# A change to a kernel

A Trainium2 kernel in raw Bass. Each change is traced through the code before it is run; then its result is given, and at the end why.

## The inputs

From the reference program:

~~~python
kernel_name = 'mk_seq_postln_d4_jaxref_r8_c8ce41'
~~~

The reference program's inputs, by name, type and shape:

~~~text
L0_attn_x: float32 [4, 512, 128]
L0_attn_QK: float32 [128, 128]
L0_attn_VO: float32 [128, 128]
L0_ffn_w1_w: float32 [512, 128]
L0_ffn_w1_s: float32 [512]
L0_ffn_w2_w: float32 [512, 128]
L0_ffn_w2_s: float32 [512]
L0_ffn_h1_w: float32 [512, 512]
L0_ffn_h1_s: float32 [512]
L0_ffn_h2_w: float32 [512, 512]
L0_ffn_h2_s: float32 [512]
L0_ffn_w3_w: float32 [128, 512]
L0_ffn_w3_s: float32 [128]
L1_attn_Wq: float32 [1024, 128]
L1_attn_Wk: float32 [256, 128]
L1_attn_Wv: float32 [256, 128]
L1_attn_Wo: float32 [128, 1024]
L1_ffn_fast_b: float32 [16, 16]
L1_ffn_w_fc: float32 [512, 128]
L1_ffn_w_proj: float32 [128, 512]
L1_ffn_u: float32 [512, 16]
L1_ffn_v: float32 [16, 128]
L1_ffn_gate: float32 []
L2_attn_W_attn: float32 [3072, 128]
L2_attn_b_attn: float32 [3072]
L2_attn_W_proj: float32 [128, 1024]
L2_attn_b_proj: float32 [128]
L2_ffn_Wg: float32 [128, 8]
L2_ffn_bg: float32 [8]
L2_ffn_W1: float32 [8, 128, 512]
L2_ffn_W2: float32 [8, 512, 128]
L2_ffn_W3: float32 [8, 128, 512]
L3_attn_Wq: float32 [128, 1024]
L3_attn_bq: float32 [1024]
L3_attn_Wk: float32 [128, 1024]
L3_attn_bk: float32 [1024]
L3_attn_Wv: float32 [128, 1024]
L3_attn_bv: float32 [1024]
L3_attn_Wo: float32 [1024, 128]
L3_attn_bo: float32 [128]
L3_ffn_router_W: float32 [128, 8]
L3_ffn_router_b: float32 [8]
L3_ffn_W1: float32 [8, 128, 512]
L3_ffn_b1: float32 [8, 512]
L3_ffn_W2: float32 [8, 512, 128]
L3_ffn_b2: float32 [8, 128]
~~~

## The kernel

This version passes the check below. Parts that the changes do not touch are left out, as marked.

~~~python
from collections import namedtuple
from contextlib import ExitStack
import numpy as np
import concourse.bass as bass
from concourse import mybir
FP32 = mybir.dt.float32
ALU = mybir.AluOpType
ACT = mybir.ActivationFunctionType
AX = mybir.AxisListType
P = 128
BATCH, T = 4, 512
NT = T // P
HID = 512
NM = HID // P
HD = 64
NH = 16
NPAIR = NH // 2
NKV = 4
NE = 8
RANK = 16
EPS = 1e-5
NEG = -1.0e38
BIG = 3.0e38
KEEP = max(1, int(T * 0.2)) - 1
ROUND = 12582912.0
SLOT = 3 * HID
NSLOT = 3
KB = 4
OWN = 8
CHUNK = 3 * 512
Chunk = namedtuple("Chunk", "half first_query ragged pieces cols")
def score_chunks():
    def pack(half, first_query, ragged, keys, starts):
        at, out = 0, []
        for k in starts:
            w = HD // 2 - first_query - (k % (HD // 2) if ragged else 0)
            out.append((k, keys, w, at))
            at += keys * NH * w
        assert at <= CHUNK
        return Chunk(half, first_query, ragged, out, at)
# ... lines 41 to 44 left out
def transformer(nc, inp, out, last_stage=8):
    ctx = ExitStack()
    with ctx:
        def sb(name, cols, rows=P):
            return ctx.enter_context(nc.sbuf_tensor(name, [rows, cols], FP32))
        sems = []
        def sem(name):
            s = ctx.enter_context(nc.semaphore(name))
            sems.append(s)
            return s
        ident = sb("ident", P)
# ... lines 56 to 95 left out
        AR, LENT = 24576, 2 * HID + 2 * NM * HID + NM * P
        arena = sb("arena", AR + LENT)
        top = [AR]
        def take(cols):
            a = arena[:, top[0]:top[0] + cols]
            top[0] += cols
            assert top[0] <= AR + LENT, top[0]
            return a
# ... lines 104 to 107 left out
        top[0] = 0
# ... lines 109 to 112 left out
        PRG = [take(2 * T) for _ in range(4)]
        PR = [PRG[j // 2][:, j % 2 * T:(j % 2 + 1) * T] for j in range(NT)]
        start = top[0]
        OT = take(T)
        QT = take(T)
        PT0 = take(NT * T)
        RB = take(T)
        RS = take(T)
        top[0] = start
        V = take(NT * NH * HD)
        QA = take(NPAIR * T)
        KA = take(NPAIR * T)
        PT = [take(2 * T) for _ in range(2)]
        BM = take(NT * T)
        SC = arena[:, 4 * NH * NT:4 * NH * NT + NT * T]
        KP = take(T)
        TK = take(16)
        assert top[0] <= AR
        top[0] = 0
        HA = take(NM * T)
        HB = take(NM * T)
        TMP = [take(T) for _ in range(2)]
        XS = [take(T) for _ in range(2)]
        HR = [take(T) for _ in range(3)]
        GT = take(T)
        L = take(NT * NE)
# ... lines 139 to 141 left out
        EX = take(NT * NE)
        G = take(NT * NE)
        sm = take(8 * NT)
        top[0] = 0
        Q3 = [take(NH * HD) for _ in range(2)]
        K3 = [take(NH * HD) for _ in range(2)]
        PMX = take(NH * HD)
        PMN = take(NH * HD)
        KH = take(NH * HD)
        QN = take(NH * HD // 2)
        RD = take(NH * HD // 2)
        AT = [take(NH * HD) for _ in range(2)]
        NB = take(NH * OWN)
        D3 = [take(CHUNK) for _ in range(5)]
        W3 = [take(CHUNK) for _ in range(2)]
        EA = take(HD * NH * OWN)
        top[0] = 0
        lat = take(HID)
        absw = take(HID)
        qw = take(HID)
        rows = take(16)
        uT = take(HID)
        vv = take(P)
        fbT = take(RANK)
        T1 = take(P)
        gate = take(1)
        psum = ctx.enter_context(nc.psum_tensor("psum", [P, 8, 512], FP32))
        psS = [psum[:, 0, :], psum[:, 1, :]]
        psT = psum[:, 2, :]
        psO = psum[:, 3, :]
        psR = [psum[:, j, 0:P] for j in (2, 5, 6, 7)]
        psN = psum[:, 4:6, :].rearrange("p a n -> p (a n)")
        def tiles(a, n=P):
            return a.rearrange("p (a n) -> p a n", n=n)
        early, rect, late = score_chunks()
        chunks = early + rect + late
        ffn0_weights = [(w1_0, inp["L0_ffn_w1_w"]), (w2_0, inp["L0_ffn_w2_w"])]
        ffn0_weights += [(tiles(w, HID), inp[f"L0_ffn_{name}_w"].rearrange("(k p) n -> p k n", p=P))
                         for w, name in zip(wh_0, ("h1", "h2"))]
        ffn0_weights += [(tiles(w3_0), inp["L0_ffn_w3_w"].rearrange("(k p) n -> p k n", p=P))]
        consts = sem("consts")
        small_in = sem("small_in")
        quant_in = sem("quant_in")
# ... lines 185 to 193 left out
        with nc.Block() as block:
            @block.sync
            def _(sp):
                sp.dma_start(uT[0:RANK, :], inp["L1_ffn_u"]).then_inc(small_in, 16)
                sp.dma_start(vv[0:RANK, :], inp["L1_ffn_v"]).then_inc(small_in, 16)
                sp.dma_start(fbT[0:RANK, 0:RANK], inp["L1_ffn_fast_b"]).then_inc(small_in, 16)
                sp.dma_start(gate, inp["L1_ffn_gate"].partition_broadcast(P)).then_inc(small_in, 16)
                for m in range(NM + 1):
                    if m > 0:
                        sp.wait_ge(q_ready, m)
                    if m < NM:
                        sp.dma_start(lat[:, 0:P], inp["L1_ffn_w_fc"][m * P:(m + 1) * P, :]).then_inc(quant_in, 16)
                    else:
                        sp.dma_start(lat, inp["L1_ffn_w_proj"]).then_inc(quant_in, 16)
            @block.scalar
            def _(act):
                def load(dst, src):
                    act.dma_start(dst, src).then_inc(weights_in, 16)
                    n_w[0] += 16
                load(wqk0[:], inp["L0_attn_QK"])
                load(wvo0[:], inp["L0_attn_VO"])
                for dst, src in ffn0_weights:
                    load(dst, src)
                for j, name in enumerate(("w1", "w2", "h1", "h2")):
                    load(s_0[:, j * NM:(j + 1) * NM], inp[f"L0_ffn_{name}_s"])
                load(s_0[:, 4 * NM:4 * NM + 1], inp["L0_ffn_w3_s"])
                load(wq1[:], inp["L1_attn_Wq"])
                for half in range(2):
                    load(tiles(wk1[:])[:, :, half * HD:(half + 1) * HD],
                         inp["L1_attn_Wk"].rearrange("d (k c) -> d k c", c=HD))
                load(wv1[:], inp["L1_attn_Wv"])
                load(tiles(wo1[:]), inp["L1_attn_Wo"].rearrange("(k p) n -> p k n", p=P))
                load(wa2[:], inp["L2_attn_W_attn"])
                load(tiles(wo2[:]), inp["L2_attn_W_proj"].rearrange("(k p) n -> p k n", p=P))
                load(ba2[:], inp["L2_attn_b_attn"])
                load(bp2[:], inp["L2_attn_b_proj"])
                load(wg2[:], inp["L2_ffn_Wg"])
                load(bg2[:], inp["L2_ffn_bg"].partition_broadcast(P))
                load(wq3[:], inp["L3_attn_Wq"])
                load(wk3[:], inp["L3_attn_Wk"])
                load(wv3[:], inp["L3_attn_Wv"])
                load(tiles(wo3[:]), inp["L3_attn_Wo"].rearrange("(k p) n -> p k n", p=P))
                load(bqkv3[0:1, :], inp["L3_attn_bq"].rearrange("(o n) -> o n", o=1))
                load(bqkv3[32:33, :], inp["L3_attn_bk"].rearrange("(o n) -> o n", o=1))
                load(bqkv3[64:65, :], inp["L3_attn_bv"].rearrange("(o n) -> o n", o=1))
                load(bo3[:], inp["L3_attn_bo"])
                load(wg3[:], inp["L3_ffn_router_W"])
                load(bg3[:], inp["L3_ffn_router_b"].partition_broadcast(P))
                load(b1_3[:], inp["L3_ffn_b1"])
                load(b2_3[0:NE, :], inp["L3_ffn_b2"])
                act.wait_ge(weights_in, n_w[0])
            @block.gpsimd
            def _(pool):
                nc.gpsimd.memset(ident[:], 0.0).then_inc(consts, 1)
                nc.gpsimd.memset(ustrict[:], 1.0).then_inc(consts, 1)
                nc.gpsimd.memset(ones[:], 1.0).then_inc(consts, 1)
                nc.gpsimd.memset(cmask[:], 0.0).then_inc(consts, 1)
                nc.gpsimd.memset(mhalf[:], -0.5).then_inc(consts, 1)
                for e in range(NE):
                    nc.gpsimd.memset(prio[:, e:e + 1], float(NE - e)).then_inc(consts, 1)
                for f in first:
                    nc.gpsimd.memset(f[:], 0.0).then_inc(consts, 1)
                pool.wait_ge(consts, 7 + NE)
                for f, far in zip(first, (-BIG, BIG)):
                    nc.gpsimd.memset(f[:].rearrange("p (h c) -> p h c", h=NH)[:, :, 0], far).then_inc(consts, 1)
                nc.gpsimd.affine_select(out=ident[:], in_=ident[:], compare_op=ALU.not_equal, fill=1.0,
                                        base=0, pattern=[[-1, P]], channel_multiplier=1).then_inc(consts, 1)
                nc.gpsimd.affine_select(out=ustrict[:], in_=ustrict[:], compare_op=ALU.is_gt, fill=0.0,
                                        base=0, pattern=[[1, P]], channel_multiplier=-1).then_inc(consts, 1)
                nc.gpsimd.affine_select(out=cmask[:, T:T + P], in_=cmask[:, T:T + P], compare_op=ALU.is_ge,
                                        fill=NEG, base=0, pattern=[[-1, P]], channel_multiplier=1).then_inc(consts, 1)
            @block.vector
            def _(dve):
                n = [0]
                def then(ins):
                    n[0] += 1
                    ins.then_inc(q_dve, 1)
                    dve.wait_ge(q_dve, n[0])
                for m in range(NM + 1):
                    cols = P if m < NM else HID
                    dve.wait_ge(quant_in, 16 * (m + 1))
                    if m > 0:
                        dve.wait_ge(q_pe, m)
                    w, a, q = lat[:, 0:cols], absw[:, 0:cols], qw[:, 0:cols]
                    then(nc.vector.tensor_scalar(a, w, -1.0, None, ALU.mult))
                    then(nc.vector.tensor_tensor(a, a, w, ALU.max))
                    then(nc.vector.tensor_reduce(rows[:, 0:1], a, AX.X, ALU.add))
                    then(nc.vector.tensor_scalar(rows[:, 1:2], rows[:, 0:1], 1.0 / cols, 1e-5, ALU.mult, ALU.max))
                    then(nc.vector.reciprocal(rows[:, 2:3], rows[:, 1:2]))
                    then(nc.vector.tensor_scalar(q, w, rows[:, 2:3], 2.0, ALU.mult, ALU.min))
                    then(nc.vector.tensor_scalar(q, q, -2.0, ROUND, ALU.max, ALU.add))
                    then(nc.vector.tensor_scalar(q, q, -ROUND, 1.0, ALU.add, ALU.min))
                    then(nc.vector.tensor_scalar(q, q, -1.0, None, ALU.max))
                    then(nc.vector.tensor_tensor(a, q, w, ALU.subtract))
                    then(nc.vector.tensor_tensor(a, a, w, ALU.add))
                    nc.vector.tensor_scalar(q, a, rows[:, 1:2], None, ALU.mult).then_inc(q_ready, 1)
                dve.wait_ge(small_in, 64)
                dve.wait_ge(lr_pe, 1)
                nc.vector.tensor_copy(T1[0:RANK, :], psT[0:RANK, 0:P]).then_inc(lr_sb, 1)
                dve.wait_ge(lr_pe, 2)
                then(nc.vector.tensor_scalar(absw, psS[1], gate, None, ALU.mult))
                dve.wait_ge(q_pe, NM + 1)
                nc.vector.tensor_tensor(wfc[:], absw, psS[0], ALU.add).then_inc(q_out, 1)
                nc.vector.tensor_copy(wpj[:], psO).then_inc(q_out, 1)
                dve.wait_ge(fold_pe, 1)
                nc.vector.tensor_tensor(bo2[:], bp2[:], psN[:, 0:1], ALU.add).then_inc(q_out, 1)
            @block.tensor
            def _(pe):
                pe.wait_ge(consts, 12 + NE)
                for m in range(NM + 1):
                    pe.wait_ge(q_ready, m + 1)
                    if m < NM:
                        last = nc.tensor.transpose(psS[0][:, m * P:(m + 1) * P], qw[:, 0:P], ident[:])
                    else:
                        for j in range(NM):
                            last = nc.tensor.transpose(psO[:, j * P:(j + 1) * P], qw[:, j * P:(j + 1) * P], ident[:])
                    last.then_inc(q_pe, 1)
                pe.wait_ge(small_in, 64)
                nc.tensor.matmul(psT[0:RANK, 0:P], fbT[0:RANK, 0:RANK], vv[0:RANK, :],
                                 start=True, stop=True).then_inc(lr_pe, 1)
                pe.wait_ge(lr_sb, 1)
                nc.tensor.matmul(psS[1], T1[0:RANK, :], uT[0:RANK, :], start=True, stop=True).then_inc(lr_pe, 1)
                pe.wait_ge(weights_in, n_w[0])
                for p in range(NPAIR):
                    last = nc.tensor.matmul(psN[:, 0:1], wo2[:, p * P:(p + 1) * P], ba2[:, 2 * NPAIR + p:2 * NPAIR + p + 1],
                                     start=p == 0, stop=p == NPAIR - 1)
                last.then_inc(fold_pe, 1)
# ... lines 321 to 324 left out
        def norm_sems(name):
            return {k: sem(f"{name}_{k}") for k in ("res", "resT", "stat", "aggr", "veps", "rstd", "x", "xps", "xT")}
        def attn_sems(name):
            return {k: sem(f"{name}_{k}") for k in (
                "q", "q_sb", "scores", "masked", "negmax", "probs", "xt", "pt", "pv", "rinv", "spread", "r", "r_sb", "OT",
                "proj")}
        def heads_sems(name):
            return {k: sem(f"{name}_{k}") for k in (
                "filled", "moved", "scores", "masked", "negmax", "probs", "rinv", "scaled", "xt", "pt", "pt_dve", "pv", "OT", "proj")}
        def ffn_sems(name):
            return {k: sem(f"{name}_{k}") for k in ("up", "act", "hid", "down")}
        def moe_sems(name):
            return {k: sem(f"{name}_{k}") for k in (
                "logits", "route", "exp", "gates", "gT", "gT_sb", "gb", "gb_sb", "up", "act", "hid", "downs")}
        w_in = [sem(f"w_in{j}") for j in range(NSLOT)]
        w0_in = sem("w0_in")
        def arrived(j):
            return w_in[j % NSLOT], 16 * sum(3 if i < NE else 2 for i in range(j % NSLOT, j + 1, NSLOT))
# ... lines 343 to 350 left out
        def x_ready(eng, stage):
            if stage > 0:
                eng.wait_ge(nrm["xT"], stage)
        def norm_pe(pe, j):
            n = nrm
            pe.wait_ge(n["res"], j + 1)
            for i in range(NT):
                nc.tensor.transpose(psR[i], rT[:, i * P:(i + 1) * P], ident[:]).then_inc(n["resT"], 1)
            for i in range(NT):
                pe.wait_ge(n["x"], NT * j + i + 1)
                last = nc.tensor.transpose(psO[:, i * P:(i + 1) * P], x[:, i * P:(i + 1) * P], ident[:])
            last.then_inc(n["xps"], 1)
        def norm_act(act, j):
            n = nrm
            act.wait_ge(n["xps"], j + 1)
            nc.scalar.activation(xT[:], psO, ACT.Copy).then_inc(n["xT"], 1)
        def norm_dve(dve, j, f, done, value, scale=None, bias=None, twice=False):
            n = nrm
            if f is None:
                return norm_rows(dve, j)
            dve.wait_ge(done, value)
            op = ALU.mult if scale is not None else ALU.add
            by = scale if scale is not None else bias if bias is not None else 0.0
            if twice:
                nc.vector.scalar_tensor_tensor(rT[:], xT[:], 2.0, f, ALU.mult, ALU.add).then_inc(n["res"], 1)
            else:
                nc.vector.scalar_tensor_tensor(rT[:], f, by, xT[:], op, ALU.add).then_inc(n["res"], 1)
            norm_rows(dve, j)
        def norm_rows(dve, j):
# ... lines 380 to 386 left out
            dve.wait_ge(n["aggr"], NT * (j + 1))
            nc.vector.tensor_scalar(veps[:], tiles(mv[:], 2)[:, :, 1], EPS, None, ALU.add).then_inc(n["veps"], 1)
            dve.wait_ge(n["rstd"], j + 1)
            for i in range(NT):
                nc.vector.tensor_scalar(x[:, i * P:(i + 1) * P], psR[i], mv[:, 2 * i:2 * i + 1],
                                        rstd[:, i:i + 1], ALU.subtract, ALU.mult).then_inc(n["x"], 1)
        def norm_pool(pool, j):
            n = nrm
            pool.wait_ge(n["veps"], j + 1)
            nc.gpsimd.tensor_tensor(rstd[:], veps[:], mhalf[:], ALU.pow).then_inc(n["rstd"], 1)
        def attn_pe(pe):
            s = a0
# ... lines 399 to 436 left out
        def attn_dve(dve):
# ... lines 438 to 448 left out
            nc.vector.tensor_tensor(OT, psO, RB, ALU.mult).then_inc(s["OT"], 1)
        def attn_pool(pool):
            s = a0
            pool.wait_ge(s["rinv"], 1)
            nc.gpsimd.tensor_scalar(tiles(RS), rinv[:, 0:NT][:, :, None].to_broadcast([P, NT, P]), 1.0, 1.0,
                                    ALU.mult, ALU.mult).then_inc(s["spread"], 1)
        BS = [psum[:, j, :] for j in (0, 1, 4, 7)]
        BF = [psum[:, j, :] for j in (2, 5, 3, 6)]
        GS = [psum[:, 0:2, :], psum[:, 2:4, :]]
        GX = psum[:, 4:6, :]
        GO = [psum[:, 6, :], psum[:, 7, :]]
        LX, LO = 2, 3
        class Group:
            def __init__(self, i, p0, first_unit):
                self.i, self.p0, self.u0 = i, p0, first_unit
                self.n = (i + 1) * P
                self.pairs = T // self.n
                self.end = first_unit + 2 * self.pairs
                self.queries = slice(i * P, (i + 1) * P)
            def cols(self, j):
                return slice(j * self.n, (j + 1) * self.n)
        def in_groups(order):
            out = []
            for i in order:
                for p0 in range(0, NPAIR, T // ((i + 1) * P)):
                    out.append(Group(i, p0, out[-1].end if out else 0))
            assert out[-1].end == NT * NH
            return out
        def two(a):
            return a.rearrange("p (a n) -> p a n", a=2)
        class Heads:
            def __init__(self, stage, s, order, share, wq, wk, wv, wo, bias):
                self.stage, self.s, self.order, self.share = stage, s, order, share
                self.groups = in_groups(order)
                self.ng = len(self.groups)
                self.wq, self.wk, self.wv, self.wo, self.bias = wq, wk, wv, wo, bias
                self.vcols = NH * HD if share == 1 else NKV * HD
                qk = [("Q", p) for p in range(NPAIR)] + [("K", p) for p in range(NPAIR // share)]
                qk.sort(key=lambda f: (f[1], f[0] == "K"))
                self.fills = qk + [("V", j) for j in range(NT * max(1, self.vcols // 512))]
                self.n_qk = len(qk)
            def half_on_dve(self):
                return self.share > 1
        A1 = Heads(2, a1, (2, 0, 1, 3), 2, wq1, wk1, wv1, wo1, None)
        A2 = Heads(4, a2, (3, 2, 0, 1), 1, wa2[:, 0:NH * HD], wa2[:, NH * HD:2 * NH * HD], wa2[:, 2 * NH * HD:3 * NH * HD], wo2, ba2)
        def heads_pe(pe, A):
# ... lines 495 to 513 left out
            if A is A2:
                pe.wait_ge(pr_["bias"], NT)
            for t in range(A.ng + LO):
                if t < A.ng:
# ... lines 518 to 567 left out
        def heads_act(act, A):
            s = A.s
            for j, (kind, a) in enumerate(A.fills):
# ... lines 571 to 575 left out
                else:
                    dst = (QA if kind == "Q" else KA)[:, a * T:(a + 1) * T]
                    if A.bias is not None:
                        c = a + (NPAIR if kind == "K" else 0)
                        bias = A.bias[:, c:c + 1]
                nc.scalar.activation(dst, BF[j % 4][:, 0:n], ACT.Identity, bias=bias).then_inc(s["moved"], 1)
            for t in range(A.ng + LO):
                if t < A.ng:
# ... lines 584 to 606 left out
        def heads_dve(dve, A):
            s = A.s
            for t in range(A.ng + LO):
# ... lines 610 to 643 left out
                if A.half_on_dve() and 0 <= b < A.ng:
                    g = A.groups[b]
                    dve.wait_ge(s["pv"], b + 1)
                    nc.vector.tensor_copy(tiles(QA, T)[:, g.p0:g.p0 + g.pairs, g.queries], tiles(GO[b % 2])[:, 0:g.pairs, :])\
                        .then_inc(s["OT"], 1)
        def heads_pool(pool, A):
            s = A.s
            for t in range(A.ng):
                g = A.groups[t]
                pool.wait_ge(s["rinv"], t + 1)
                for j in range(g.pairs):
                    for half in range(2):
                        u = g.u0 + 2 * j + half
                        pr = two(PRG[t % 4])[:, half, g.cols(j)]
                        nc.gpsimd.tensor_scalar(pr, pr, rinv[:, u:u + 1], 1.0, ALU.mult, ALU.mult).then_inc(s["scaled"], 1)
        def prune_scores_pe(pe):
            pe.wait_ge(a2["moved"], 2)
            for i in range(NT):
                nc.tensor.matmul(BS[i][:, 0:(i + 1) * P], QA[0:HD, i * P:(i + 1) * P], KA[0:HD, 0:(i + 1) * P],
                                 start=True, stop=True).then_inc(pr_["s0"], 1)
        def prune_sums_pe(pe):
            pe.wait_ge(pr_["step"], NT)
            for i in A2.order:
                for jt in range(i, -1, -1):
                    n = (jt + 1) * P
                    last = nc.tensor.matmul(BS[i][:, 0:n], ustrict[:] if jt == i else ones[:], SC[:, jt * T:jt * T + n],
                                            start=jt == i, stop=jt == 0, skip_group_check=True)
                last.then_inc(pr_["ff"], 1)
        def prune_pool(pool):
            for i in range(NT):
                pool.wait_ge(pr_["sc"], 2 + i)
                v = SC[:, i * T + i * P:i * T + (i + 1) * P]
                nc.gpsimd.affine_select(out=v, in_=v, compare_op=ALU.is_gt, fill=0.0, base=0,
                                        pattern=[[-1, P]], channel_multiplier=1).then_inc(pr_["step"], 1)
        prune_chain = sem("prune_chain")
        chained = [0]
        def then(dve, ins):
            chained[0] += 1
            ins.then_inc(prune_chain, 1)
            dve.wait_ge(prune_chain, chained[0])
        def prune_dve(dve):
            nc.vector.memset(tiles(SC, T)[:, :, 0:1], 0.0).then_inc(pr_["sc"], 1)
            for i in range(NT):
                dve.wait_ge(pr_["s0"], 1 + i)
                nc.vector.tensor_scalar(SC[:, i * T + 1:i * T + (i + 1) * P], BS[i][:, 1:(i + 1) * P], HD ** -0.5, 0.0,
                                        ALU.mult, ALU.max).then_inc(pr_["sc"], 1)
            for j, i in enumerate(A2.order):
                c = (i + 1) * P
                dve.wait_ge(pr_["ff"], j + 1)
                nc.vector.scalar_tensor_tensor(BM[:, i * T:i * T + c], BS[i][:, 0:c], -(HD ** 0.5), cmask[:, T + P - c:T + P],
                                               ALU.mult, ALU.add).then_inc(pr_["bias"], 1)
            dve.wait_ge(pr_["bias"], NT)
            for r in range(NH):
                prune_round(dve, A2.order[0], r)
        def prune_round(dve, i, r):
            c = (i + 1) * P
            W, K = BM[:, i * T:i * T + c], KP[:, 0:c]
# ... lines 701 to 711 left out
        ROUNDS = -(-KEEP // 8)
        TAKEN = 2 * NEG
# ... lines 714 to 758 left out
        def ffn0_dve(dve):
            s = f0
            for m in range(NM):
                dve.wait_ge(s["up"], 2 * m + 2)
                dve.wait_ge(s["act"], m + 1)
                nc.vector.scalar_tensor_tensor(HA[:, m * T:(m + 1) * T], up_bank(m, 1), s_0[:, NM + m:NM + m + 1], TMP[m % 2],
                                               ALU.mult, ALU.mult).then_inc(s["hid"], 1)
        def ffn1_pe(pe):
            s = f1
            x_ready(pe, 3)
            for m in range(NM):
                if m >= 2:
                    pe.wait_ge(s["hid"], m - 1)
                nc.tensor.matmul(psS[m % 2], wfc[:, m * P:(m + 1) * P], xT[:], start=True, stop=True).then_inc(s["up"], 1)
            for m in range(NM):
                pe.wait_ge(s["hid"], m + 1)
                last = nc.tensor.matmul(psO, wpj[:, m * P:(m + 1) * P], HA[:, m * T:(m + 1) * T],
                                        start=m == 0, stop=m == NM - 1)
            last.then_inc(s["down"], 1)
        def ffn1_act(act):
            s = f1
            for m in range(NM):
                act.wait_ge(s["up"], m + 1)
                if m >= 2:
                    act.wait_ge(s["hid"], m - 1)
                nc.scalar.activation(TMP[m % 2], psS[m % 2], ACT.Relu).then_inc(s["act"], 1)
        def ffn1_dve(dve):
            s = f1
            for m in range(NM):
                dve.wait_ge(s["act"], m + 1)
                nc.vector.tensor_tensor(HA[:, m * T:(m + 1) * T], TMP[m % 2], psS[m % 2], ALU.mult).then_inc(s["hid"], 1)
        def moe_sp(sp, names, base):
            for e in range(NE):
                j = base + e
                if e >= NSLOT or base > 0:
                    sp.wait_ge(*slot_free(j))
                slot = stream[j % NSLOT]
                sp.dma_start(slot[:, 0:HID], inp[names[0]][e]).then_inc(w_in[j % NSLOT], 16)
                if len(names) == 3:
                    sp.dma_start(slot[:, HID:2 * HID], inp[names[2]][e]).then_inc(w_in[j % NSLOT], 16)
                sp.dma_start(tiles(slot[:, 2 * HID:3 * HID]), inp[names[1]][e].rearrange("(k p) n -> p k n", p=P))\
                    .then_inc(w_in[j % NSLOT], 16)
        def slot_free(j):
            k = j - NSLOT
            return (m2["downs"], (k + 1) * NM) if k < NE else (m3["downs"], (k - NE + 1) * NM)
        def up_bank(n, j):
            return psum[:, (0, 1, 6, 7)[2 * (n % 2) + j], :]
# ... lines 806 to 815 left out
            def spread(e):
                if e > 0:
                    pe.wait_ge(s["gb_sb"], e)
                for i in range(NT):
                    g = G[:, i * NE + e:i * NE + e + 1]
                    last = nc.tensor.matmul(psT[:, i * P:(i + 1) * P], g.to_broadcast([P, P]), ident[:],
                                            start=True, stop=True, is_transpose=True)
                last.then_inc(s["gb"], 1)
            def down(n):
                e, m = n // NM, n % NM
                slot = stream[(base + e) % NSLOT]
                pe.wait_ge(s["hid"], n + 1)
                if n == 0 and not top2:
                    pe.wait_ge(s["gT_sb"], 1)
                nc.tensor.matmul(psO, slot[:, 2 * HID + m * P:2 * HID + (m + 1) * P], HR[n % 3],
                                 start=n == 0, stop=top2 and n == NE * NM - 1).then_inc(s["downs"], 1)
# ... lines 832 to 857 left out
        def moe_act(act, s, top2):
            act.wait_ge(s["route"], 1)
            if top2:
                nc.scalar.activation(sm[:, 2 * NT:3 * NT], sm[:, 2 * NT:3 * NT], ACT.Exp).then_inc(s["exp"], 1)
            else:
                nc.scalar.activation(EX, L2, ACT.Exp).then_inc(s["exp"], 1)
                act.wait_ge(s["gT"], 1)
                nc.scalar.activation(GT[0:NE, :], psO[0:NE, :], ACT.Copy).then_inc(s["gT_sb"], 1)
            for n in range(NE * NM):
# ... lines 867 to 877 left out
                else:
                    nc.scalar.activation(TMP[n % 2], up_bank(n // 2, n % 2), ACT.Relu, bias=b1_3[:, n:n + 1]).then_inc(s["act"], 1)
        moe_chain = {id(m2): sem("m2_chain"), id(m3): sem("m3_chain")}
        def moe_dve(dve, s, bg, top2):
            n_ = [0]
            chain = moe_chain[id(s)]
            def then(ins):
                n_[0] += 1
                ins.then_inc(chain, 1)
                dve.wait_ge(chain, n_[0])
            def over_tiles(a):
                return a[:, :, None].to_broadcast([P, NT, NE])
# ... lines 890 to 893 left out
            def first_best(dst, src):
                then(nc.vector.tensor_reduce(m1, src, AX.X, ALU.max))
                then(nc.vector.tensor_tensor(dst, src, over_tiles(m1), ALU.is_equal))
                then(nc.vector.tensor_tensor(dst, dst, pr3, ALU.mult))
                then(nc.vector.tensor_reduce(mm, dst, AX.X, ALU.max))
                then(nc.vector.tensor_tensor(dst, dst, over_tiles(mm), ALU.is_equal))
# ... lines 900 to 941 left out
        psV = psum[:, 0:2, :].rearrange("p a n -> p (a n)")
        psM = [psum[:, 3, :], psum[:, 2, :]]
        psA = [psum[:, 4, :], psum[:, 5, :]]
        psD = [psum[:, 6, :], psum[:, 7, :]]
        scratch = psum[:, 2, :]
        HB_ = NH * HD // 2
        NC = len(chunks)
        NALL = NT * NC
        EARLY, LATE = len(early), len(early) + len(rect)
        Q0_AT, MAX_0, FINISH_0, V1_AT = 0, 1, 3, 3
        PROJ_AT, RESIDUAL, FINISH_1 = EARLY, EARLY + 1, EARLY + 2
        FILL_AT = {EARLY + 2 + j: j for j in range(4)}
        MOVE_AT = {c + 1: j for c, j in FILL_AT.items()}
# ... lines 955 to 957 left out
        OWN_AT = {c: own[10 * (c - 2):10 * (c - 1)] for c in range(2, NC - 3)}
        assert sum(len(o) for o in OWN_AT.values()) == len(own)
        own_pieces = [(0, 12), (12, 12), (24, 8), (32, 12), (44, 12), (56, 8)]
        OWN_W = {NC - 3: (0, 1), NC - 2: (2, 3), NC - 1: (4, 5)}
        by_step = [[("chunk", c)] + [("own", o) for o in OWN_W.get(c, ())] for c in range(NC)]
        in_order = [item for step in by_step for item in step]
        NW = len(in_order)
        def w_count(tt, item):
            return tt * NW + in_order.index(item) + 1
        def chunk_w(n):
            return w_count(n // NC, ("chunk", n % NC))
        def of_piece(buf, piece):
            k, nk, w, at = piece
            return buf[:, at:at + nk * NH * w].rearrange("p (k q h) -> p k q h", h=NH, k=nk)
        def keys_on(a, k, nk, w):
            v = a[:, NH * k:NH * (k + nk)].rearrange("p (k h) -> p k h", h=NH)
            return v[:, :, None, :].to_broadcast([P, nk, w, NH])
        def queries_on(a, ch, piece):
            k, nk, w, at = piece
            return a[:, NH * ch.first_query:NH * (ch.first_query + w)][:, None, :].to_broadcast([P, nk, NH * w])
        def qk_bank(tt, j):
            return psum[:, (4, 5, 3, 2)[j], :] if tt == 0 else scratch
        def fill_qk(pe, tt, j):
# ... lines 981 to 989 left out
            w, row, c = (wk3, wq3)[j // 2], 32 * (1 - j // 2), slice(j % 2 * 512, j % 2 * 512 + 512)
            ps = qk_bank(tt, j)
            nc.tensor.matmul(ps, xT[:, tt * P:(tt + 1) * P], w[:, c], start=True, stop=False)
            nc.tensor.matmul(ps, ones[row:row + 1, :], bqkv3[row:row + 1, c], start=False, stop=True)\
                .then_inc(c3["qk"], 1)
        def fill_v(pe, tt, j):
            c = slice(j * 512, (j + 1) * 512)
            nc.tensor.matmul(psV[:, c], xT[:, tt * P:(tt + 1) * P], wv3[:, c], start=True, stop=False)
            nc.tensor.matmul(psV[:, c], ones[64:65, :], bqkv3[64:65, c], start=False, stop=True).then_inc(c3["v"], 1)
        def project_out(pe, tt):
            s = c3
            pe.wait_ge(s["attn"], 2 * tt + 2)
            for f in range(NPAIR):
                last = nc.tensor.matmul(scratch[:, 0:P], wo3[:, f * P:(f + 1) * P], AT[tt % 2][:, f * P:(f + 1) * P],
                                        start=f == 0, stop=f == NPAIR - 1)
            last.then_inc(s["proj"], 1)
        def sum_chunk(ps, buf, n):
            ch = chunks[n % NC]
            first = n % NC in (0, EARLY)
            for k, nk, w, at in ch.pieces:
                for j in range(nk):
                    seen = w - j if ch.ragged else w
                    for f in range(0, seen, 8):
                        rows = NH * min(8, seen - f)
                        c, to = at + NH * (j * w + f), NH * (ch.first_query + f)
                        last = nc.tensor.matmul(ps[ch.half][0:rows, to:to + P], buf[:, c:c + rows], ident[:],
                                                start=first, stop=False, is_transpose=True, skip_group_check=True)
                        first = False
            return last
        def sum_own(ps, buf, first_key, keys):
            for j in range(keys):
                k = first_key + j
                rows = NH * min(OWN, HD - k)
                last = nc.tensor.matmul(ps[0][0:rows, 0:P], buf[:, j * NH * OWN:j * NH * OWN + rows], ident[:],
                                        start=False, stop=k == HD - 1, is_transpose=True, skip_group_check=True)
            return last
        def channel_pe(pe):
            s = c3
            x_ready(pe, 6)
            for j in range(4):
                fill_qk(pe, 0, j)
            fill_v(pe, 0, 0)
            pe.wait_ge(s["kh"], 2)
            for n in range(NALL + 1):
                tt, c = n // NC, n % NC
                if n < NALL:
                    if tt > 0 and c == 0:
                        pe.wait_ge(s["attn"], 2 * tt - 1)
                    if tt > 0 and c == EARLY:
                        pe.wait_ge(s["attn"], 2 * tt)
                    pe.wait_ge(s["e"], n + 1)
                    sum_chunk(psD, D3[n % 5], n).then_inc(s["den"], 1)
                    for o in OWN_W.get(c, ()):
                        k, nk = own_pieces[o]
                        pe.wait_ge(s["own"], (tt + 1) * len(own))
                        sum_own(psD, EA[:, k * NH * OWN:(k + nk) * NH * OWN], k, nk).then_inc(s["own_den"], 1)
                if n > 0:
                    weighed(pe, n - 1)
                if n == NALL:
                    break
                if c == V1_AT:
                    if tt > 0:
                        pe.wait_ge(s["w"], tt * NW)
                    fill_v(pe, tt, 1)
                if c == PROJ_AT and tt > 0:
                    pe.wait_ge(s["d"], tt * NC + EARLY)
                    project_out(pe, tt - 1)
                if c in FILL_AT and tt + 1 < NT:
                    fill_qk(pe, tt + 1, FILL_AT[c])
                if c == V0_AT and tt + 1 < NT:
                    pe.wait_ge(s["w"], w_count(tt, ("own", 2)))
                    fill_v(pe, tt + 1, 0)
            project_out(pe, NT - 1)
        def weighed(pe, n):
            s = c3
            for item in by_step[n % NC]:
                w = w_count(n // NC, item)
                pe.wait_ge(s["w"], w)
                buf = W3[(w - 1) % 2]
                if item[0] == "chunk":
                    last = sum_chunk(psA, buf, n)
                else:
                    last = sum_own(psA, buf, *own_pieces[item[1]])
                last.then_inc(s["num"], 1)
        def channel_act(act):
            s = c3
            def move_qk(tt, j):
                dst = (K3, Q3)[j // 2][tt % 2]
                act.wait_ge(s["qk"], 4 * tt + j + 1)
                if tt >= 2:
                    act.wait_ge(s["prod"], (tt - 1) * NC)
                nc.scalar.activation(dst[:, j % 2 * 512:j % 2 * 512 + 512], qk_bank(tt, j), ACT.Copy,
                                     scale=HD ** -0.5 if j >= 2 else 1.0).then_inc(s["qk_sb"], 1)
                if j < 2:
                    by_head = KH.rearrange("p (h c) -> p c h", h=NH)[:, j * HD // 2:(j + 1) * HD // 2, :]
                    nc.scalar.activation(by_head, qk_bank(tt, j).rearrange("p (c h) -> p c h", h=NH), ACT.Copy)\
                        .then_inc(s["kh"], 1)
            def own_scores(tt, c):
                by_key = EA.rearrange("p (k n) -> p k n", k=HD)
                keys = K3[tt % 2].rearrange("p (k h) -> p h k", h=NH)
                if c == min(OWN_AT):
                    act.wait_ge(s["neg"], tt + 1)
                    if tt > 0:
                        act.wait_ge(s["w"], tt * NW)
                        act.wait_ge(s["own_den"], tt * len(own_pieces))
                for r, h in OWN_AT[c]:
                    j = r * NH + h
                    nc.scalar.activation(by_key[:, 0:HD - r, j], keys[:, h, 0:HD - r], ACT.Exp, bias=NB[:, j:j + 1],
                                         scale=Q3[tt % 2][:, j:j + 1]).then_inc(s["own"], 1)
            for j in range(4):
                move_qk(0, j)
            act.wait_ge(s["qk_sb"], 4)
            for n in range(NALL):
                tt, c = n // NC, n % NC
                cols = chunks[c].cols
                act.wait_ge(s["d"], n + 1)
                nc.scalar.activation(D3[n % 5][:, 0:cols], D3[n % 5][:, 0:cols], ACT.Exp).then_inc(s["e"], 1)
                if c == Q0_AT and tt > 0:
                    act.wait_ge(s["qk_sb"], 4 * tt + 4)
                    nc.scalar.activation(psM[0], Q3[tt % 2][:, 0:HB_], ACT.Copy).then_inc(s["q_ps"], 1)
                if tt + 1 < NT and c in MOVE_AT:
                    move_qk(tt + 1, MOVE_AT[c])
                if c in OWN_AT:
                    own_scores(tt, c)
        def channel_pool(pool):
            s = c3
            for n in range(NALL):
                tt, c = n // NC, n % NC
                ch = chunks[c]
                if c == 0:
                    pool.wait_ge(s["qk_sb"], 4 * tt + 4)
                if n >= 5:
                    pool.wait_ge(s["w"], chunk_w(n - 5))
                    pool.wait_ge(s["den"], n - 4)
                q_half = Q3[tt % 2][:, ch.half * HB_:(ch.half + 1) * HB_]
                for piece in ch.pieces:
# ... lines 1126 to 1129 left out
        def channel_dve(dve):
            s = c3
            chain = [0]
            def then(ins):
                chain[0] += 1
                ins.then_inc(s["chain"], 1)
                dve.wait_ge(s["chain"], chain[0])
            def scan_keys(tt):
                dve.wait_ge(s["kh"], 2 * tt + 2)
                for dst, f, op in ((PMX, first[0], ALU.max), (PMN, first[1], ALU.min)):
                    last = nc.vector.tensor_tensor_scan(dst, f[:], KH, 0.0, ALU.add, op)
                then(last)
            def maxima(tt, half):
# ... lines 1143 to 1154 left out
                if half == 0:
                    if tt > 0:
                        dve.wait_ge(s["own"], tt * len(own))
                    nc.vector.tensor_scalar(NB, psM[0][:, 0:NH * OWN], -1.0, None, ALU.mult).then_inc(s["neg"], 1)
            def subtract(n):
                ch = chunks[n % NC]
                dve.wait_ge(s["prod"], n + 1)
                for piece in ch.pieces:
                    k, nk, w, at = piece
                    d = D3[n % 5][:, at:at + nk * NH * w].rearrange("p (k n) -> p k n", k=nk)
                    last = nc.vector.tensor_tensor(d, d, queries_on(psM[ch.half], ch, piece), ALU.subtract)
                last.then_inc(s["d"], 1)
            def weigh(n):
                tt, c = n // NC, n % NC
                for item in by_step[c]:
                    w_ = w_count(tt, item)
                    buf = W3[(w_ - 1) % 2]
                    if w_ > 2:
                        dve.wait_ge(s["num"], w_ - 2)
                    if item[0] == "chunk":
                        dve.wait_ge(s["e"], n + 1)
                        if c == 0:
                            dve.wait_ge(s["v"], 2 * tt + 1)
                        if c == LATE:
                            dve.wait_ge(s["v"], 2 * tt + 2)
                        for piece in chunks[c].pieces:
                            k, nk, w, at = piece
                            last = nc.vector.tensor_tensor(of_piece(buf, piece), of_piece(D3[n % 5], piece),
                                                           keys_on(psV, k, nk, w), ALU.mult)
                    else:
                        dve.wait_ge(s["own"], (tt + 1) * len(own))
                        k, nk = own_pieces[item[1]]
                        at = k * NH * OWN
                        last = nc.vector.tensor_tensor(of_piece(buf, (k, nk, OWN, 0)), of_piece(EA, (k, nk, OWN, at)),
                                                       keys_on(psV, k, nk, OWN), ALU.mult)
                    last.then_inc(s["w"], 1)
            def finish(tt, half):
                done = tt * NC + (EARLY if half == 1 else NC)
                dve.wait_ge(s["den"], done)
                if half == 0:
                    dve.wait_ge(s["own_den"], (tt + 1) * len(own_pieces))
                then(nc.vector.reciprocal(RD, psD[half]))
                dve.wait_ge(s["num"], chunk_w(done - 1) if half == 1 else (tt + 1) * NW)
                if tt >= 2:
                    dve.wait_ge(s["proj"], tt - 1)
                nc.vector.tensor_tensor(AT[tt % 2][:, half * HB_:(half + 1) * HB_], RD, psA[half], ALU.mult)\
                    .then_inc(s["attn"], 1)
                dve.wait_ge(s["attn"], 2 * tt + 2 - half)
            def residual(tt):
                t = slice(tt * P, (tt + 1) * P)
                dve.wait_ge(s["proj"], tt + 1)
                done = nrm["res"] if tt == NT - 1 else s["rT"]
                nc.vector.scalar_tensor_tensor(rT[:, t], scratch[:, 0:P], bo3[:, 0:1], xT[:, t], ALU.add, ALU.add)\
                    .then_inc(done, 1)
# ... lines 1209 to 1235 left out
        with nc.Fori(0, BATCH) as b:
            with nc.Block() as block:
                @block.sync
                def _(sp):
                    xin = inp["L0_attn_x"][bass.ds(b, 1)].rearrange("o (i p) d -> p (o i) d", p=P)
                    sp.dma_start(tiles(x[:]), xin).then_inc(x_in, 16)
                    moe_sp(sp, ("L2_ffn_W1", "L2_ffn_W2", "L2_ffn_W3"), 0)
                    moe_sp(sp, ("L3_ffn_W1", "L3_ffn_W2"), NE)
                    sp.wait_ge(nrm["xT"], 7)
                    for dst, src in ffn0_weights:
                        sp.dma_start(dst, src).then_inc(w0_in, 16)
                    sp.wait_ge(nrm["x"], 8 * NT)
                    y = out[bass.ds(b, 1)].rearrange("o (i p) d -> p (o i) d", p=P)
                    sp.dma_start(y, tiles(x[:])).then_inc(y_out, 16)
                    sp.wait_ge(y_out, 16)
                    sp.wait_ge(w0_in, 16 * len(ffn0_weights))
                @block.tensor
                def _(pe):
                    pe.wait_ge(x_in, 16)
                    for i in range(NT):
                        last = nc.tensor.transpose(psO[:, i * P:(i + 1) * P], x[:, i * P:(i + 1) * P], ident[:])
                    last.then_inc(x0["xps"], 1)
                    pe.wait_ge(x0["xT"], 1)
                    attn_pe(pe)
                    norm_pe(pe, 0)
                    ffn0_pe(pe)
                    norm_pe(pe, 1)
                    heads_pe(pe, A1)
                    norm_pe(pe, 2)
                    ffn1_pe(pe)
                    norm_pe(pe, 3)
                    heads_pe(pe, A2)
                    norm_pe(pe, 4)
                    moe_pe(pe, m2, 5, wg2, True, 0)
                    norm_pe(pe, 5)
                    channel_pe(pe)
                    norm_pe(pe, 6)
                    moe_pe(pe, m3, 7, wg3, False, NE)
                    norm_pe(pe, 7)
                @block.scalar
                def _(act):
                    act.wait_ge(x0["xps"], 1)
                    nc.scalar.activation(xT[:], psO, ACT.Copy).then_inc(x0["xT"], 1)
                    attn_act(act)
                    norm_act(act, 0)
                    ffn0_act(act)
                    norm_act(act, 1)
                    heads_act(act, A1)
                    norm_act(act, 2)
                    ffn1_act(act)
                    norm_act(act, 3)
                    heads_act(act, A2)
                    norm_act(act, 4)
                    moe_act(act, m2, True)
                    norm_act(act, 5)
                    channel_act(act)
                    norm_act(act, 6)
                    moe_act(act, m3, False)
                    norm_act(act, 7)
                @block.vector
                def _(dve):
                    attn_dve(dve)
                    norm_dve(dve, 0, psS[0], a0["proj"], 1)
                    ffn0_dve(dve)
                    norm_dve(dve, 1, psO, f0["down"], 1, scale=s_0[:, 4 * NM:4 * NM + 1])
                    heads_dve(dve, A1)
                    norm_dve(dve, 2, psS[0], a1["proj"], 1)
                    ffn1_dve(dve)
                    norm_dve(dve, 3, psO, f1["down"], 1)
                    prune_dve(dve)
                    heads_dve(dve, A2)
                    norm_dve(dve, 4, psS[0], a2["proj"], 1, bias=bo2[:, 0:1])
                    moe_dve(dve, m2, bg2, True)
                    norm_dve(dve, 5, psO, m2["downs"], NE * NM, twice=True)
                    channel_dve(dve)
                    norm_dve(dve, 6, None, None, 0)
                    moe_dve(dve, m3, bg3, False)
                    norm_dve(dve, 7, psO, m3["downs"], NE * NM + 1)
                @block.gpsimd
                def _(pool):
                    attn_pool(pool)
                    norm_pool(pool, 0)
                    norm_pool(pool, 1)
                    heads_pool(pool, A1)
                    norm_pool(pool, 2)
                    norm_pool(pool, 3)
                    prune_pool(pool)
                    heads_pool(pool, A2)
                    norm_pool(pool, 4)
                    norm_pool(pool, 5)
                    channel_pool(pool)
                    norm_pool(pool, 6)
                    norm_pool(pool, 7)
# ... lines 1329 to 1331 left out
_TRANSPOSED = ["L0_ffn_w1_w", "L0_ffn_w2_w", "L0_ffn_h1_w", "L0_ffn_h2_w", "L0_ffn_w3_w", "L1_attn_Wq", "L1_attn_Wk",
               "L1_attn_Wv", "L1_attn_Wo", "L1_ffn_u", "L1_ffn_fast_b", "L2_attn_W_attn", "L2_attn_W_proj"]
_BY_FEATURE_TILE = ["L0_ffn_w1_s", "L0_ffn_w2_s", "L0_ffn_h1_s", "L0_ffn_h2_s", "L0_ffn_w3_s", "L2_attn_b_attn",
                    "L2_attn_b_proj", "L3_attn_bo", "L3_ffn_b1"]
_BY_CHANNEL = ["L3_attn_Wq", "L3_attn_bq", "L3_attn_Wk", "L3_attn_bk", "L3_attn_Wv", "L3_attn_bv"]
_LAST_FIRST = ["L3_attn_Wq", "L3_attn_bq"]
def kernel(**inputs):
# ... lines 1339 to 1342 left out
    for name, a in inputs.items():
# ... lines 1344 to 1356 left out
        aps[name] = nc.dram_tensor(f"in_{name}", a.shape, mybir.dt.from_np(a.dtype), kind="ExternalInput").ap()
    out = nc.dram_tensor("out_x", (BATCH, T, P), FP32, kind="ExternalOutput").ap()
# ... lines 1359 to 1362 left out
~~~

## The check

Each version is built for the chip and then run in the instruction-level simulator with its race detector on. The run must end, and the outputs must be finite and agree with the reference within bounds. A version can fail by a data race, a semaphore race, a deadlock, NaN or inf, wrong values, a read of memory that it has not written, or a refusal by the build. The simulator fills memory that was never written with NaN and refuses most reads of bytes that still belong to an earlier tile.

## Change 1, to the kernel above

~~~diff
--- before.py
+++ after.py
@@ -154,6 +154,7 @@
         NB = take(NH * OWN)
         D3 = [take(CHUNK) for _ in range(5)]
         W3 = [take(CHUNK) for _ in range(2)]
+        own_from = top[0]
         EA = take(HD * NH * OWN)
         top[0] = 0
         lat = take(HID)
@@ -253,7 +254,8 @@
                     nc.gpsimd.memset(prio[:, e:e + 1], float(NE - e)).then_inc(consts, 1)
                 for f in first:
                     nc.gpsimd.memset(f[:], 0.0).then_inc(consts, 1)
-                pool.wait_ge(consts, 7 + NE)
+                nc.gpsimd.memset(arena[:, own_from:AR], 0.0).then_inc(consts, 1)
+                pool.wait_ge(consts, 8 + NE)
                 for f, far in zip(first, (-BIG, BIG)):
                     nc.gpsimd.memset(f[:].rearrange("p (h c) -> p h c", h=NH)[:, :, 0], far).then_inc(consts, 1)
                 nc.gpsimd.affine_select(out=ident[:], in_=ident[:], compare_op=ALU.not_equal, fill=1.0,
@@ -299,7 +301,7 @@
                 nc.vector.tensor_tensor(bo2[:], bp2[:], psN[:, 0:1], ALU.add).then_inc(q_out, 1)
             @block.tensor
             def _(pe):
-                pe.wait_ge(consts, 12 + NE)
+                pe.wait_ge(consts, 13 + NE)
                 for m in range(NM + 1):
                     pe.wait_ge(q_ready, m + 1)
                     if m < NM:
@@ -1016,11 +1018,13 @@
                                                 start=first, stop=False, is_transpose=True, skip_group_check=True)
                         first = False
             return last
+        def by_key(a):
+            return a.rearrange("p (n k) -> p k n", k=HD)
         def sum_own(ps, buf, first_key, keys):
             for j in range(keys):
                 k = first_key + j
                 rows = NH * min(OWN, HD - k)
-                last = nc.tensor.matmul(ps[0][0:rows, 0:P], buf[:, j * NH * OWN:j * NH * OWN + rows], ident[:],
+                last = nc.tensor.matmul(ps[0][0:rows, 0:P], buf[:, j, 0:rows], ident[:],
                                         start=False, stop=k == HD - 1, is_transpose=True, skip_group_check=True)
             return last
         def channel_pe(pe):
@@ -1042,7 +1046,7 @@
                     for o in OWN_W.get(c, ()):
                         k, nk = own_pieces[o]
                         pe.wait_ge(s["own"], (tt + 1) * len(own))
-                        sum_own(psD, EA[:, k * NH * OWN:(k + nk) * NH * OWN], k, nk).then_inc(s["own_den"], 1)
+                        sum_own(psD, by_key(EA)[:, k:k + nk, :], k, nk).then_inc(s["own_den"], 1)
                 if n > 0:
                     weighed(pe, n - 1)
                 if n == NALL:
@@ -1069,7 +1073,8 @@
                 if item[0] == "chunk":
                     last = sum_chunk(psA, buf, n)
                 else:
-                    last = sum_own(psA, buf, *own_pieces[item[1]])
+                    k, nk = own_pieces[item[1]]
+                    last = sum_own(psA, tiles(buf), k, nk)
                 last.then_inc(s["num"], 1)
         def channel_act(act):
             s = c3
@@ -1085,7 +1090,6 @@
                     nc.scalar.activation(by_head, qk_bank(tt, j).rearrange("p (c h) -> p c h", h=NH), ACT.Copy)\
                         .then_inc(s["kh"], 1)
             def own_scores(tt, c):
-                by_key = EA.rearrange("p (k n) -> p k n", k=HD)
                 keys = K3[tt % 2].rearrange("p (k h) -> p h k", h=NH)
                 if c == min(OWN_AT):
                     act.wait_ge(s["neg"], tt + 1)
@@ -1094,7 +1098,7 @@
                         act.wait_ge(s["own_den"], tt * len(own_pieces))
                 for r, h in OWN_AT[c]:
                     j = r * NH + h
-                    nc.scalar.activation(by_key[:, 0:HD - r, j], keys[:, h, 0:HD - r], ACT.Exp, bias=NB[:, j:j + 1],
+                    nc.scalar.activation(EA[:, j * HD:(j + 1) * HD - r], keys[:, h, 0:HD - r], ACT.Exp, bias=NB[:, j:j + 1],
                                          scale=Q3[tt % 2][:, j:j + 1]).then_inc(s["own"], 1)
             for j in range(4):
                 move_qk(0, j)
@@ -1184,9 +1188,8 @@
                     else:
                         dve.wait_ge(s["own"], (tt + 1) * len(own))
                         k, nk = own_pieces[item[1]]
-                        at = k * NH * OWN
-                        last = nc.vector.tensor_tensor(of_piece(buf, (k, nk, OWN, 0)), of_piece(EA, (k, nk, OWN, at)),
-                                                       keys_on(psV, k, nk, OWN), ALU.mult)
+                        e = EA.rearrange("p (q h k) -> p k q h", k=HD, h=NH)[:, k:k + nk]
+                        last = nc.vector.tensor_tensor(of_piece(buf, (k, nk, OWN, 0)), e, keys_on(psV, k, nk, OWN), ALU.mult)
                     last.then_inc(s["w"], 1)
             def finish(tt, half):
                 done = tt * NC + (EARLY if half == 1 else NC)
~~~

### Trace

1. Hunks in order.
 - `own_from = top[0]` records the column where `EA` begins.
 - A new Pool memset of `arena[:, own_from:AR]` increments `consts`; Pool's wait becomes `8 + NE`.
 - PE's `consts` wait becomes `13 + NE`.
 - New helper `by_key(a)`: "p (n k) -> p k n". `sum_own` now indexes `buf[:, j, 0:rows]`.
 - `channel_pe` passes `by_key(EA)[:, k:k + nk, :]` for the denominators in `psD`.
 - `weighed` passes `tiles(buf)` for the numerators in `psA`.
 - The local `by_key` in `own_scores` is removed, and the exp writes `EA[:, j * HD:(j + 1) * HD - r]`.
 - `weigh` reads `EA` as "p (q h k) -> p k q h".

2. Counts on `consts`. Before the first wait there are 5 single memsets, 8 for `prio` and 2 for `first`: 15 = 7 + NE, and the new one makes 16 = 8 + NE. After it come 2 far memsets and 3 affine_selects: 21 = 13 + NE. Both waits ask for the full count at their point, so each is met only when every increment has arrived. `consts` is incremented only by Pool. No other wait on it is printed.

3. Where `EA` lies. `Q3` and `K3` take 4096 columns. `PMX`, `PMN` and `KH` bring the total to 7168, `QN` and `RD` to 8192, `AT` to 10240, `NB` to 10368, `D3` (5 x 1536) to 18048 and `W3` to 21120. So `own_from` = 21120 and `EA` is 21120..29312. AR is 24576 and AR + LENT is 30208, so `EA` runs over the boundary. Its first 3456 columns are arena scratch and its last 4736 lie in the lent part. The allocation size is unchanged.

4. Does the preamble memset collide with anything? It covers columns 21120..24575. Preamble scratch `lat` through `gate` begins at 0 and ends near 2500. The ScalarE queue's weight loads with arena destinations lie in the lent part, from AR upwards (the taking lines 104-107 are left out, but LENT = 1024 + 4096 + 512 is exactly `w1_0`, `w2_0`, two `wh_0` and `w3_0`). The slice ends before AR. It is a plain SBUF write by Pool, legal for that engine. Nothing shares those bytes in that block.

5. Exp writes. `own_scores` takes j = r*16 + h and writes HD - r elements from j*64. With r = 0, h = 0: columns 0..63. With r = 1, h = 0, j = 16: 1024..1086. With r = 7, h = 15, j = 127: 8128..8184. The input `keys[:, h, 0:HD - r]` also has HD - r elements, so shapes agree. Element (n = j, k) lands at j*64 + k, which is what "p (n k)" with k = 64 decodes. The removed local name has no remaining printed user in `channel_act`; the new function sits in the enclosing scope, ahead of its use.

6. Holes: for r >= 1 the last r elements of each 64-column row are never written by exp. Who reads them? `sum_own` uses rows = 16 * min(8, 64 - k). At k = 56 rows = 128, so r reaches 7 and k < 64 - 7 = 57 holds. At k = 57 rows = 112 (r up to 6, needs k < 58). At k = 63 rows = 16 (r = 0). Every element read by PE was written.

7. `weigh` does read holes: it takes all OWN = 8 values of r for every k in the piece. The last piece (56, 8) touches k = 57..63 with r = 7, and so on. The first hole is at j = 16, column 1024 + 63 = 1087 of `EA`, arena 22207. Is it initialised? Holes with arena column below 24576 were zeroed by the memset before the Block ends. Holes above lie in the lent weights, loaded by `load(dst, src)` with ScalarE waiting on `weights_in`. So no read meets unwritten bytes, in batch 0 at least.

8. Could another stage leave something bad in the zeroed holes? The attention overlay has PRG 4096, V 4096, QA 4096, KA 4096, PT 2048, BM 2048, KP 512 and TK 16: 21008, plus what lines 109-112 take. Those lines are left out; `SC` starting at `4 * NH * NT` = 256 points to 256 columns, giving an end of 21264. KP and TK then overlap `EA` columns 0..143 only. Those are rows j = 0..2 with r = 0, which have no hole and are fully rewritten by exp. The printed MoE takes are far smaller. On this count the holes below AR remain zero over the batches.

9. Holes above AR in later batches: sync waits `nrm["xT"]` 7, then reloads all five weight tensors and waits `w0_in` before the block ends. That wait follows norm 6, which follows the channel stage's final projection and hence its `sum_own` and `weigh`. Those holes hold finite weights again before the next batch. Products of holes go to `W3` entries that the rows bound in step 6 also keeps PE from reading, so they reach no output.

10. `W3` layout. `of_piece(buf, (k, nk, OWN, 0))` writes [nk, 8, 16] contiguously, 128 columns per key. `tiles(buf)` splits 1536 into 12 x 128. For piece (0, 12), j = 0..11 uses j*128..j*128 + 127, the old address. For (56, 8), j = 7 means k = 63 and rows 16. Same bytes as the previous slice form.

11. Denominator operand: `by_key(EA)[:, k:k + nk, :]`, then `[:, j, 0:rows]`, gives column k + j + 64*n. For k = 32, j = 0, n = 17 it is 32 + 1088 = 1120, which exp wrote as r = 1, h = 1, k = 32. The stationary AP is [128 partitions, rows at step 64 elements]. Per the Trainium skill's SBUF page, partitions come from dim 0 and later dims are element steps along the partition; that holds here, and 64 fits the step field. The PSUM destination and flags are unchanged.

12. `weigh` operand: `e` is [P, nk, 8, 16] with steps 1, 1024, 64. The index is q*1024 + h*64 + k = (16q + h)*64 + k, agreeing with step 5. It has three free dims, like the `keys_on(psV, ...)` input (steps 16, 0, 1). One input is SBUF and one is PSUM, within the one-PSUM-input rule for VectorE. fp32 alignment holds.

13. Are the waits still enough? Readers wait `own >= (tt + 1) * len(own)`, the total of all exps of the tile. At tt = 1 ScalarE waits `w >= NW` and `own_den >= 6` before overwriting, so both DVE and PE readers of the old tile are complete. The bytes moved within `EA`, but each guard covers the whole buffer. KP's overlap is ordered by `neg`, which DVE posts after the pruning. No order is lost.

14. Weighing: addresses agree in all three places, counts match, no new wait lacks increments. The riskiest new access is DVE's read of the holes; `nc.gpsimd.memset(arena[:, own_from:AR], 0.0)` with the weight loads above AR closes it. What remains is unseen allocation lines. The forecast is that the version passes.

Verdict before the run: it passes the check (chance of passing: 89 in 100).

### Result

The version passed the check. It also gave the right result on a Trainium2 chip.

## Why change 1 passed

A near version read memory that it had not written, or went out of bounds:

~~~text
RuntimeError: Attempt to read data for sbuf tensor arena (id: 50) accessed memory that's partially uninitialized
~~~

From that version to this one:

~~~diff
--- before.py
+++ after.py
@@ -155,4 +155,5 @@
         D3 = [take(CHUNK) for _ in range(5)]
         W3 = [take(CHUNK) for _ in range(2)]
+        own_from = top[0]
         EA = take(HD * NH * OWN)
         top[0] = 0
@@ -254,5 +255,6 @@
                 for f in first:
                     nc.gpsimd.memset(f[:], 0.0).then_inc(consts, 1)
-                pool.wait_ge(consts, 7 + NE)
+                nc.gpsimd.memset(arena[:, own_from:AR], 0.0).then_inc(consts, 1)
+                pool.wait_ge(consts, 8 + NE)
                 for f, far in zip(first, (-BIG, BIG)):
                     nc.gpsimd.memset(f[:].rearrange("p (h c) -> p h c", h=NH)[:, :, 0], far).then_inc(consts, 1)
@@ -300,5 +302,5 @@
             @block.tensor
             def _(pe):
-                pe.wait_ge(consts, 12 + NE)
+                pe.wait_ge(consts, 13 + NE)
                 for m in range(NM + 1):
                     pe.wait_ge(q_ready, m + 1)
~~~

The riskiest place is the set of `EA` elements that the exp never writes. The exp now fills `EA[:, j * HD:(j + 1) * HD - r]`, so every row with r ≥ 1 leaves its last r columns unwritten. `weigh` still multiplies all OWN = 8 values of r for each key, so its last piece (56, 8) reads them.

`EA` begins at arena column 21120 and crosses AR = 24576. The first hole is j = 16, `EA` column 1087, arena column 22207, which is below AR. In the kernel before the change the layout was key-major: the first hole was k = 57, j = 112, arena column 28528. All its holes lay above AR, in columns that the FFN weight loads likely fill (the lines that allocate them are left out).

The change moves some holes below AR and adds `nc.gpsimd.memset(arena[:, own_from:AR], 0.0)`. Holes below AR hold zero, and those above likely hold weights, as before the change. The products stay finite, and `buf[:, j, 0:rows]` keeps them out of the sums.

The near version differs only by that memset, its `own_from` and the two `consts` counts. Its message names `arena` as partially uninitialized but no instruction; the reader is likely `weigh`'s last own piece. The rule that memory must be written before it is read comes from the check and the message.

The trace in hindsight. The forecast was right. Step 7 decided it: it found the hole at arena column 22207 and named the memset that covers it. Step 6 showed that the sums on PE read no hole, and step 2's counts recount to 16 and 21. One number is off: step 4 says the preamble scratch "ends near 2500"; it ends at 2337, which leaves the conclusion intact. Steps 4 and 8 rest on left-out allocation lines for the lent weights and for the 256 columns before `PRG`. The pass agrees with them in effect but prints no addresses. The near version's error settles step 7's question of whether the holes matter. The result also gives no sign of the lost ordering that step 13 ruled out.

To carry over. When a layout change moves the elements that a partial write leaves out, work out their new addresses and find who initialises them for every full-width reader, even if the resulting products are discarded.
